# A change to a kernel

A Trainium2 kernel in raw Bass for eight cores. Each change is traced through the code before it is run; then its result is given, and at the end why.

## The inputs

From the reference program:

~~~python
kernel_name = 'mk_seq_postln_d1_jaxref_1024_821260'
def setup_inputs(seed: int = 0):
    np.random.seed(seed)
    _w = jnp.asarray
    def _L0_attn_setup():
        import jax, jax.numpy as jnp
        import numpy as np
        from math import sqrt
        DIM, RANK, NHEADS = (1024, 64, 16)
        B, T = (2, 2048)
        key = jax.random.key(seed)
        kx, kq, kk, kv = jax.random.split(key, 4)
        QK_a = sqrt(6.0 / (RANK + DIM))
        VO_a = sqrt(6.0 / (NHEADS * DIM + DIM))
        x = jax.random.normal(kx, (B, T, DIM), dtype=jnp.float32)
        Q = jax.random.uniform(kq, (NHEADS, RANK, DIM), jnp.float32, -QK_a, QK_a)
        K = jax.random.uniform(kk, (NHEADS, RANK, DIM), jnp.float32, -QK_a, QK_a)
        VO = jax.random.uniform(kv, (NHEADS, DIM, DIM), jnp.float32, -VO_a, VO_a)
        return {'x': x, 'Q': Q, 'K': K, 'VO': VO}
    _L0_attn_in = _L0_attn_setup()
    def _L0_ffn_setup():
        import jax, jax.numpy as jnp
        import numpy as np
        D_MODEL, D_FF, RANK = (1024, 4096, 256)
        B, S = (4, 4096)
        key = jax.random.key(seed)
        ks = jax.random.split(key, 7)
        return {'x': jax.random.normal(ks[0], (B, S, D_MODEL), dtype=jnp.float32), 'U1': jax.random.normal(ks[1], (D_MODEL, RANK), dtype=jnp.float32) * 0.02, 'V1': jax.random.normal(ks[2], (RANK, D_FF), dtype=jnp.float32) * 0.02, 'b1': jnp.zeros((D_FF,), dtype=jnp.float32), 'U2': jax.random.normal(ks[3], (D_FF, RANK), dtype=jnp.float32) * 0.02, 'V2': jax.random.normal(ks[4], (RANK, D_MODEL), dtype=jnp.float32) * 0.02, 'b2': jnp.zeros((D_MODEL,), dtype=jnp.float32)}
    _L0_ffn_in = _L0_ffn_setup()
    _d = {
        "L0_attn_x": _L0_attn_in["x"],
        "L0_attn_Q": _L0_attn_in["Q"],
        "L0_attn_K": _L0_attn_in["K"],
        "L0_attn_VO": _L0_attn_in["VO"],
        "L0_ffn_U1": _L0_ffn_in["U1"],
        "L0_ffn_V1": _L0_ffn_in["V1"],
        "L0_ffn_b1": _L0_ffn_in["b1"],
        "L0_ffn_U2": _L0_ffn_in["U2"],
        "L0_ffn_V2": _L0_ffn_in["V2"],
        "L0_ffn_b2": _L0_ffn_in["b2"],
    }
    _x0 = _d["L0_attn_x"]
    _d["L0_attn_x"] = jax.random.normal(jax.random.fold_in(jax.random.key(seed), 1), (4, 4096, 1024), dtype=_x0.dtype)
    del _x0
    return _d
~~~

## The kernel

This version passes the check below. Parts that the changes do not touch are left out, as marked.

~~~python
import contextlib
import numpy as np
import concourse.bass as bass
import concourse.mybir as mybir
from concourse.bass_utils import run_bass_kernel_spmd
F32 = mybir.dt.float32
BF = mybir.dt.bfloat16
ACT = mybir.ActivationFunctionType
ALU = mybir.AluOpType
D = 1024
T = 4096
TQ = 2048
NH = 16
R = 64
NB = 4
TB = 512
NTT = TB // 128
NUC = T // 128
NDC = D // 128
DFF = 4096
RK = 256
NFT = DFF // 128
EPS = 1e-5
# ... lines 24 to 30 stand in the diff
    x = nc.dram_tensor("x", [T, D], F32, kind="ExternalInput").ap()
    q_in = nc.dram_tensor("q", [NH, R, D], F32, kind="ExternalInput").ap()
    k_in = nc.dram_tensor("k", [NH, R, D], F32, kind="ExternalInput").ap()
    vo_in = nc.dram_tensor("vo", [NH, D, D], F32, kind="ExternalInput").ap()
    u1_in = nc.dram_tensor("u1", [D, RK], F32, kind="ExternalInput").ap()
    v1_in = nc.dram_tensor("v1", [RK, DFF], F32, kind="ExternalInput").ap()
    b1_in = nc.dram_tensor("b1", [DFF], F32, kind="ExternalInput").ap()
    u2_in = nc.dram_tensor("u2", [DFF, RK], F32, kind="ExternalInput").ap()
    v2_in = nc.dram_tensor("v2", [RK, D], F32, kind="ExternalInput").ap()
# ... lines 40 to 82 stand in the diff
        s_idn = sem("s_idn")
        s_kld = [sem(f"s_kld{i}") for i in range(4)]
        s_qld = [sem(f"s_qld{i}") for i in range(4)]
        s_xld = [sem(f"s_xld{i}") for i in range(8)]
        s_tp = sem("s_tp")
        s_tpe = sem("s_tpe")
# ... lines 89 to 94 stand in the diff
        s_nM = sem("s_nM")
        s_f = sem("s_f")
        s_ex = sem("s_ex")
# ... lines 98 to 104 stand in the diff
        s_vol = [sem("s_vol0"), sem("s_vol1")]
        s_vog = sem("s_vog")
        s_voe = sem("s_voe")
        s_xa = [sem(f"s_xa{tt}") for tt in range(NTT)]
# ... lines 109 to 111 left out
        s_eps1 = sem("s_eps1")
        s_rs1 = sem("s_rs1")
        s_h1 = sem("s_h1")
# ... lines 115 to 124 stand in the diff
        s_pve = sem("s_pve")
        s_hm = sem("s_hm")
        s_gl = sem("s_gl")
# ... lines 128 to 135 left out
        s_nmr = sem("s_nmr")
        s_o3 = sem("s_o3")
        s_y = [sem(f"s_y{b}") for b in range(NB)]
# ... lines 139 to 145 stand in the diff
            vo_sb = vo_t.ap()
            pT = [sb("pT0", [128, NDC * TB], BF), sb("pT1", [128, NDC * TB], BF)]
            att = sb("att", [128, NTT * D], F32)
            nm = [sb("nm0", [128, NST], F32), sb("nm1", [128, NST], F32)]
            nM = sb("nM", [128, NST], F32)
            f0 = sb("f0", [128, NST], F32)
            z = [sb("z0", [128, NST], F32), sb("z1", [128, NST], F32)]
            Z = sb("Z", [128, NST], F32)
            rz = sb("rz", [128, NST], F32)
            h1b = sb("h1b", [128, D], BF)
            b1sb = sb("b1sb", [128, NFT], F32)
            bst = sb("bst", [128, 24], F32)
            mv = sb("mv", [128, 8], F32)
# ... lines 159 to 172 stand in the diff
            NHC = 6
            Hc = [x_tok.ap()[:, 22528 + 512 * i:22528 + 512 * (i + 1)] for i in range(NHC)]
            p1 = [x_tok.ap()[:, 25600 + 1024 * i:25600 + 1024 * (i + 1)] for i in range(2)]
            q2 = [x_tok.ap()[:, 27648 + 1024 * i:27648 + 1024 * (i + 1)] for i in range(2)]
            def vo_step(m, s):
                return (0, 1, 0, 1, 2, 3, 2, 3)[s], (0, 0, 1, 1, 1, 1, 0, 0)[s] ^ (m % 2)
            idn = sb("idn", [128, 128], BF)
            wst = [ET[0].ap()[:, 0:8192], ET[0].ap()[:, 8192:16384]]
            xT = [ET[1].ap()[:, i * 4096:(i + 1) * 4096] for i in range(4)]
            xT.append(att.ap()[:, 0:2048].bitcast(BF))
            slot = [att.ap()[:, 2048 + 256 * i:2048 + 256 * (i + 1)].bitcast(BF)
                    for i in range(NSL)]
            def wT(kind, pr):
                if kind == "K":
                    return vo_sb[:, pr * D:(pr + 1) * D]
                return pT[pr // 4].ap()[:, (pr % 4) * D:(pr % 4 + 1) * D]
            def res(b, tt):
                if b == 3:
                    return att.ap()[:, tt * D:(tt + 1) * D]
# ... lines 192 to 199 stand in the diff
            pv = [stH.enter_context(nc.psum_tensor(f"pv{i}", [128, 512], F32))
                  for i in range(2)]
            pst = [ps_sc.ap()[:, i * 512:(i + 1) * 512].bitcast(BF) for i in range(4)]
# ... lines 203 to 212 stand in the diff
                a = att.ap()[:, tt * D:(tt + 1) * D]
                e.tensor_scalar(a, a, mv.ap()[:, 2 * tt:2 * tt + 1], rstd.ap()[:, tt:tt + 1],
                                ALU.subtract, ALU.mult).then_inc(s_h1, 1)
                e.wait_ge(s_h1, k + 1)
                if b < NB - 1:
                    if k >= 1:
                        e.wait_ge(s_hbst, 16 * k)
                    e.tensor_copy(h1b.ap()[:, :], a).then_inc(s_h1b, 1)
                else:
                    e.wait_ge(s_attg, 8 * NM)
                    e.tensor_copy(h1b3[:, tt * D:(tt + 1) * D], a).then_inc(s_h1b, 1)
            def tensor_a(e):
                def burst(q):
                    hd, tt, half = q // 8, (q % 8) // 2, q % 2
                    if q % 8 == 0:
                        e.wait_ge(s_hld[hd % 2], 64 * (hd // 2 + 1))
                    if q >= 1:
                        e.wait_ge(s_ex, q)
                    else:
                        e.wait_ge(s_tpe, len(tile_no))
                    for c in range(2):
                        for hf in range(2):
                            r0 = 64 * hf
                            mm = e.matmul(
                                ps_sc.ap()[:, hf * 1024 + c * 512:hf * 1024 + c * 512 + 512],
                                xqh[hd % 2].ap()[r0:r0 + 64, tt * 128:(tt + 1) * 128],
                                xkh[hd % 2].ap()[r0:r0 + 64,
                                                 half * 1024 + c * 512:
                                                 half * 1024 + c * 512 + 512],
                                start=True, stop=True)
                            if c == 1:
                                mm.then_inc(s_sc, 1)
# ... lines 245 to 262 stand in the diff
                    tt, eh = vo_step(m, s)
                    w = vo_sb if m < NM - 1 else vo_last
                    if s == 0:
                        e.wait_ge(s_pTe, 8 * (m + 1))
                    if s in (0, 2):
                        if m < NM - 1:
# ... lines 269 to 273 left out
                    for dc in range(NDC):
                        v0 = (eh * NDC + dc) * 512
                        mm = e.matmul(pv[vi % 2].ap()[:, 0:512],
                                      pT[m % 2].ap()[:, dc * 512 + tt * 128:
                                                     dc * 512 + (tt + 1) * 128],
                                      w[:, v0:v0 + 512],
                                      start=(dc == 0), stop=(dc == NDC - 1))
                        if dc == NDC - 1:
                            mm.then_inc(s_vog, 1)
                def transpose_tile(t):
                    n, kind, i = tile_no[t], t[0], t[1]
# ... lines 285 to 287 left out
                    else:
                        e.wait_ge((s_kld if kind == "k" else s_qld)[i // 2], 16)
                        src, col = wst[0 if kind == "k" else 1], i * D
                    if n >= 4:
                        e.wait_ge(s_tpe, n - 3)
                    for dc in range(NDC):
                        tp = e.transpose(pst[n % 4][:, dc * 128:(dc + 1) * 128],
                                         src[:, col + dc * 128:col + (dc + 1) * 128],
                                         idn.ap()[:, :])
                        if dc == NDC - 1:
                            tp.then_inc(s_tp, 1)
                def project(t):
                    n, (kind, i, pr) = proj_no[t], t
                    e.wait_ge(s_tpe, max(tile_no["x", 4 * i + 3], tile_no[kind.lower(), pr]) + 1)
                    if n >= 4:
                        e.wait_ge(s_pje, n - 3)
                    for dc in range(NDC):
                        mm = e.matmul(pp[n % 4].ap()[:, 0:512],
                                      wT(kind, pr)[:, dc * 128:(dc + 1) * 128],
                                      xT[i % NXT][:, dc * 512:(dc + 1) * 512],
# ... lines 308 to 313 stand in the diff
                        transpose_tile(t)
                    elif t[0] == "B":
                        burst(t[1])
                    else:
                        project(t)
                for m in range(NM + 1):
                    for s in range(8):
                        if m < NM:
# ... lines 322 to 327 stand in the diff
                tensor_ffn(e)
            def tensor_ffn(e):
                def bank(n):
                    if n >= 2:
                        e.wait_ge(s_pve, n - 1)
                    else:
                        e.wait_ge(s_voe, 8 * NM - 1 + n)
# ... lines 335 to 341 stand in the diff
                        mm = e.matmul(o, U1sb.ap()[:, dc * RK + rt * 128:dc * RK + rt * 128 + 128],
                                      hT[b][:, dc * 512:(dc + 1) * 512],
                                      start=(dc == 0), stop=(dc == NDC - 1))
                        if dc == NDC - 1:
                            mm.then_inc(s_pvg, 1)
                def v1(F):
                    b, ft = F // NFT, F % NFT
                    if ft == 0:
                        e.wait_ge(s_pve, pv_no("u1", b, 1) + 1)
                        e.wait_ge(s_w[1], 16)
                    if ft == 16:
                        e.wait_ge(s_w[2], 16)
# ... lines 354 to 360 stand in the diff
                        mm = e.matmul(ps_sc.ap()[:, (F % 4) * 512:(F % 4) * 512 + 512],
                                      w[:, c:c + 128], p1[b % 2][:, rc * 512:(rc + 1) * 512],
                                      start=(rc == 0), stop=(rc == 1))
                        if rc == 1:
                            mm.then_inc(s_hm, 1)
                def u2(F):
# ... lines 367 to 388 stand in the diff
                                      V2sb.ap()[:, r2 * D + dh * 512:r2 * D + dh * 512 + 512],
# ... lines 390 to 395 stand in the diff
                    v1(F)
                for F in range(NB * NFT):
                    b, ft = F // NFT, F % NFT
                    if F + 3 < NB * NFT:
                        v1(F + 3)
# ... lines 401 to 406 stand in the diff
                    v2(NB - 1, i)
            def scalar_a(e):
                for t, n in tile_no.items():
                    kind, i = t
                    e.wait_ge(s_tp, n + 1)
                    if kind != "x":
                        e.copy(wT(kind.upper(), i), pst[n % 4]).then_inc(s_tpe, 1)
                    else:
                        c, j = i // 4, i % 4
                        if j == 0 and c >= NXT:
                            e.wait_ge(s_pj, last_use(c - NXT) + 1)
                        e.copy(xT[c % NXT].rearrange("p (dc t) -> p dc t", dc=NDC)[
# ... lines 419 to 429 stand in the diff
                        e.wait_ge(s_nM, n + 1)
# ... lines 431 to 438 stand in the diff
                        if m >= NH and 0 <= turn < 8:
                            b, tt = m // NH - 1, turn // 2
                            rows = slice(b * 512 + tt * 128, b * 512 + (tt + 1) * 128)
                            if turn % 2 == 0:
                                e.wait_ge(s_h1b, 4 * b + tt + 1)
                                e.dma_start(h1_d[rows, :], att.ap()[:, tt * D:(tt + 1) * D]
                                            ).then_inc(s_h1st, 16)
                                e.dma_start(hb_d[rows, :], h1b.ap()[:, :]
                                            ).then_inc(s_hbst, 16)
                            else:
                                e.wait_ge(s_h1st, 16 * (4 * b + tt + 1))
# ... lines 450 to 455 stand in the diff
                    ft = F % NFT
                    e.wait_ge(s_hm, F + 1)
                    if F >= NHC:
                        e.wait_ge(s_u2, 2 * (F - NHC + 1))
                    e.activation(Hc[F % NHC], ps_sc.ap()[:, (F % 4) * 512:(F % 4) * 512 + 512],
                                 ACT.Gelu_apprx_tanh, bias=b1sb.ap()[:, ft:ft + 1]
                                 ).then_inc(s_gl, 1)
                for tt in range(NTT):
                    e.wait_ge(s_nmr, tt + 1)
                    r = res(NB - 1, tt)
                    e.activation(r, r, ACT.Identity, bias=nmr.ap()[:, tt:tt + 1],
                                 scale=rstd.ap()[:, tt:tt + 1]).then_inc(s_o3, 1)
            def vector_a(e):
                def ln1_stats(b, s):
# ... lines 470 to 472 left out
                    e.bn_stats(bst.ap()[:, b0 + 6 * eh:b0 + 6 * eh + 6],
                               att.ap()[:, tt * D + eh * 512:tt * D + eh * 512 + 512]
# ... lines 475 to 481 left out
                def norm(n):
                    e.wait_ge(s_ex, 2 * n + 2)
                    e.scalar_tensor_tensor(st(Z, n), st(z[0], n), st(f0, n), st(z[1], n),
# ... lines 485 to 490 stand in the diff
                    e.tensor_reduce(st(nm[half], n), ps_sc.ap()[:, :],
                                    axis=mybir.AxisListType.X, op=ALU.max, negate=True
                                    ).then_inc(s_mx, 1)
# ... lines 494 to 513 stand in the diff
                    else:
                        e.tensor_copy(slot[n % NSL], pp[n % 4].ap()[:, 0:512]
                                      ).then_inc(s_pje, 1)
                for t in order:
                    if t[0] in "KQ":
                        projected(t)
                    elif t[0] == "B":
                        burst(t[1])
                for m in range(NM + 1):
                    for s in range(8):
                        if m < NM:
                            gi = 8 * m + s
                            e.wait_ge(s_attg, gi + 1)
                            if m >= 2 and s == 0:
                                e.wait_ge(s_vog, 8 * (m - 1))
                            e.tensor_copy(pT[m % 2].ap()[:, s * 512:(s + 1) * 512],
                                          pa[gi % 2].ap()[:, 0:512]).then_inc(s_pTe, 1)
                        if m >= 1:
# ... lines 532 to 537 left out
                            e.wait_ge(s_vog, vi + 1)
# ... lines 539 to 556 left out
            def vector_ffn(e):
                def u1_evict(b):
                    if b >= 2:
                        e.wait_ge(s_hm, NFT * (b - 1))
                    for rt in range(2):
                        n = pv_no("u1", b, rt)
                        e.wait_ge(s_pvg, n + 1)
                        e.tensor_copy(p1[b % 2][:, rt * 512:(rt + 1) * 512],
                                      pv[n % 2].ap()[:, 0:512]).then_inc(s_pve, 1)
                def q2_evict(b):
                    e.wait_ge(s_u2, 2 * NFT * (b + 1))
                    if b >= 2:
                        e.wait_ge(s_pvg, pv_no("v2", b - 2, 7) + 1)
                    for r2 in range(2):
                        e.tensor_copy(q2[b % 2][:, r2 * 512:(r2 + 1) * 512],
                                      pa[r2].ap()[:, 0:512]).then_inc(s_q2e, 1)
# ... lines 573 to 578 left out
                def v2_evict(b):
                    e.wait_ge(s_hres, 4 * (b + 1))
                    for i in range(8):
# ... lines 582 to 585 left out
                        e.wait_ge(s_pvg, n + 1)
                        e.tensor_tensor(r, pv[n % 2].ap()[:, 0:512], r, ALU.add
                                        ).then_inc(s_pve, 1)
                        e.wait_ge(s_pve, n + 1)
                        b0 = 12 * (tt % 2)
                        e.bn_stats(bst.ap()[:, b0 + 6 * dh:b0 + 6 * dh + 6], r).then_inc(s_bn2, 1)
                        if dh == 1:
# ... lines 593 to 595 left out
                            if tt >= 1 and b < NB - 1:
                                norm2(b, tt - 1)
                    if b < NB - 1:
                        norm2(b, 3)
                u1_evict(0)
                for tt in range(NTT):
                    ln1_normalise(e, NB - 1, tt)
                for b in range(NB):
                    if b >= 1:
# ... lines 605 to 610 stand in the diff
                v2_evict(NB - 1)
            def sync_a(e):
                def load_head(hd):
                    b, h = hd // NH, hd % NH
                    pr, hh = h // 2, h % 2
                    if hd >= 2:
# ... lines 617 to 627 stand in the diff
                                    ).then_inc(s_hld[hd % 2], 16)
# ... lines 629 to 634 stand in the diff
                    for tt in range(NTT):
# ... lines 636 to 668 stand in the diff
                                ).then_inc(s_hrl[b % 2], 16)
# ... lines 670 to 681 stand in the diff
                            e.wait_ge(s_o, 4 * b + tt + 1)
                        else:
# ... lines 684 to 689 left out
                for b in range(NB):
                    e.wait_ge(s_y[b], 64)
            def gpsimd_a(e):
# ... lines 693 to 715 left out
                def add_b2(b):
                    if b < NB - 1:
                        e.wait_ge(s_hrl[b % 2], 16 * (b // 2 + 1))
                    for tt in range(NTT):
                        if b == NB - 1:
                            e.wait_ge(s_h1b, 4 * b + tt + 1)
# ... lines 722 to 728 left out
                def load_w(k, src_t, i, done):
                    e.dma_start(wst[k][:, i * 2 * D:(i + 1) * 2 * D].rearrange(
                        "p (pr d) -> p pr d", pr=2),
                        src_t.rearrange("h r d -> (h r) d")[i * 256:(i + 1) * 256, :].rearrange(
                            "(pr p) d -> p pr d", p=128)).then_inc(done[i], 16)
                load_x(0)
                e.memset(idn.ap()[:, :], 1.0).then_inc(s_one, 1)
                e.wait_ge(s_one, 1)
                e.affine_select(idn.ap()[:, :], idn.ap()[:, :], [[1, 128]], ALU.is_equal, 0.0,
# ... lines 738 to 742 left out
                    load_w(1, q_in, i, s_qld)
                for i in range(2, 8):
# ... lines 745 to 760 stand in the diff
                    e.dma_start(
                        w[:, eh * 4096:(eh + 1) * 4096].rearrange("p (dc e) -> p dc e", dc=NDC),
                        vo_in[m % NH, :, eh * 512:(eh + 1) * 512].rearrange(
                            "(dc p) e -> p dc e", p=128)).then_inc(done[eh], 16)
                load_vo(0, 0, vo_sb, s_vod)
                load_vo(0, 1, vo_sb, s_vod)
                for m in range(1, NM - 1):
# ... lines 768 to 772 left out
                    e.wait_ge(s_vog, 8 * (m - 1) + 6)
                    load_vo(m, m % 2, vo_sb, s_vod)
                    if ln:
                        root1(b, 2)
                    e.wait_ge(s_vog, 8 * (m - 1) + 8)
                    load_vo(m, 1 - m % 2, vo_sb, s_vod)
                    if ln:
                        root1(b, 3)
                e.wait_ge(s_sc, 2 * NQ)
# ... lines 782 to 792 stand in the diff
                load_vo(NM - 1, 0, vo_last, s_vol)
                e.dma_start(V1a.rearrange("p (rc f) -> p rc f", rc=2),
                            v1_in[:, 0:2048].rearrange("(rc p) f -> p rc f", p=128)
                            ).then_inc(s_w[1], 16)
                e.wait_ge(s_attg, 8 * NM)
                e.dma_start(V1b.rearrange("p (rc f) -> p rc f", rc=2),
                            v1_in[:, 2048:4096].rearrange("(rc p) f -> p rc f", p=128)
                            ).then_inc(s_w[2], 16)
                e.dma_start(b2row, b2_in.rearrange("(o d) -> o d", o=1).to_broadcast([128, D])
                            ).then_inc(s_b2, 16)
                for tt in range(NTT):
                    root1(NB - 1, tt)
# ... lines 805 to 807 left out
                for tt in range(NTT):
# ... lines 809 to 822 left out
def kernel(L0_attn_x, L0_attn_Q, L0_attn_K, L0_attn_VO,
           L0_ffn_U1, L0_ffn_V1, L0_ffn_b1, L0_ffn_U2, L0_ffn_V2, L0_ffn_b2):
    xs = np.ascontiguousarray(np.asarray(L0_attn_x, dtype=np.float32))
    Q = np.ascontiguousarray(np.asarray(L0_attn_Q, dtype=np.float32))
    K = np.ascontiguousarray(np.asarray(L0_attn_K, dtype=np.float32))
# ... lines 828 to 852 left out
~~~

## The check

Each version is built for the chip and then run in the instruction-level simulator with its race detector on. The run must end, and the outputs must be finite and agree with the reference within bounds. A version can fail by a data race, a semaphore race, a deadlock, NaN or inf, wrong values, a read of memory that it has not written, or a refusal by the build. The simulator fills memory that was never written with NaN and refuses most reads of bytes that still belong to an earlier tile. The race detector takes semaphore waits and drains, with what follows from them, as order. Queue order serves between TensorE's matmuls and transposes, except in the row-tile case below; on another engine it does not order a compute instruction's write after an earlier compute instruction's read, whatever the distance. It also counts as data races, when nothing orders them, two engines on one PSUM bank and 32-partition quadrant, reads included; two matmuls from different row tiles of one tiling mode into one bank and quadrant; and two Pool instructions in which different Q7 cores both read or both write the same 16 partitions, the cores being counted from each operand's start partition. A wait on an engine's compute instruction covers its earlier compute instructions. Most reads of SBUF or PSUM bytes last written under another tensor's name are refused, padding included.

## Change 1, to the kernel above

~~~diff
--- before.py
+++ after.py
@@ -24,7 +24,7 @@
 QK_SCALE = 1.0 / 32.0
 NM = NB * NH
 NQ = 8 * NM
-LEAD = 11
+LEAD = 10
 NST = 16
 def build_nc():
     nc = bass.Bass("TRN2", target_bir_lowering=False)
@@ -40,43 +40,62 @@
     b2_in = nc.dram_tensor("b2", [D], F32, kind="ExternalInput").ap()
     xk_d = nc.dram_tensor("xk_d", [NH // 2, 2, 128, T // 2], BF, kind="Internal").ap()
     xq_d = nc.dram_tensor("xq_d", [NH // 2, 128, TQ], BF, kind="Internal").ap()
+    et_d = nc.dram_tensor("et_d", [2, NTT, 128, T // 2], BF, kind="Internal").ap()
     h1_d = nc.dram_tensor("h1_d", [TQ, D], F32, kind="Internal").ap()
     hb_d = nc.dram_tensor("hb_d", [TQ, D], BF, kind="Internal").ap()
     y = nc.dram_tensor("y", [TQ, D], F32, kind="ExternalOutput").ap()
     sem = nc.alloc_semaphore
     with contextlib.ExitStack() as stA:
         x_tok = stA.enter_context(nc.sbuf_tensor("x_tok", [128, NUC * D], BF))
-        order = []
-        order += [("x", j) for j in range(4)]
+        order = [("x", j) for j in range(4)] + [("k", 0), ("k", 1)]
         for pr in range(8):
-            order += [("k", pr), ("K", 0, pr)]
+            order += [("K", 0, pr)]
+            order += [("k", pr + 2)] if pr < 6 else []
         order += [("x", 4 + j) for j in range(4)]
-        order += [("K", 1, pr) for pr in range(8)]
         for pr in range(8):
-            order += [("q", pr), ("Q", 0, pr), ("Q", 1, pr)]
-        order += [("x", 8 + j) for j in range(4)]
+            order += [("K", 1, pr)]
+            order += [("q", (pr - 1) // 2)] if pr in (1, 3, 5) else []
         for pr in range(8):
-            order += [("K", 2, pr), ("Q", 2, pr)]
-            if pr >= 4:
-                order += [("x", 8 + pr)]
-        for i in range(3, 8):
-            order += [("K", i, 0)]
-            if i < 7:
-                order += [("x", 4 * (i + 1) + j) for j in range(4)]
-        n_early = len(order)
-        order += [("K", i, pr) for pr in range(1, 8) for i in range(3, 8)]
-        order += [("Q", 3, pr) for pr in range(8)]
+            order += [("Q", 0, pr), ("Q", 1, pr)]
+            order += [("q", pr + 3)] if pr < 5 else []
+            order += [("x", 8 + pr - 4)] if pr >= 4 else []
+        for pr in range(8):
+            order += [("K", 2, pr), ("x", 12 + pr), ("Q", 2, pr)]
+        rest = [("K", i, pr) for pr in range(1, 8) for i in range(3, 8)]
+        rest += [("Q", 3, pr) for pr in range(8)]
+        fill = [("K", 3, 0), ("K", 4, 0)] + rest[:2]
+        order += [fill[0], ("x", 20), ("x", 21), fill[1], ("x", 22), ("x", 23),
+                  fill[2], ("x", 24), ("x", 25), ("K", 5, 0), ("x", 26), ("x", 27),
+                  fill[3], ("x", 28), ("x", 29), ("K", 6, 0), ("x", 30), ("x", 31)]
+        rest = rest[2:]
+        order += [rest[0], rest[5], ("K", 7, 0)]
+        rest = rest[1:5] + rest[6:]
+        n_early = len([t for t in order if t[0] in "KQ"])
         late = []
-        for j, t in enumerate(order[n_early:]):
-            if j >= 6 and (j - 6) % 3 == 0 and (j - 6) // 3 < LEAD:
-                late.append(("B", (j - 6) // 3))
+        for j, t in enumerate(rest):
+            if j >= 5 and (j - 5) % 3 == 0 and (j - 5) // 3 < LEAD:
+                late.append(("B", (j - 5) // 3))
             late.append(t)
-        order = order[:n_early] + late
+        order = order + late
         tile_no = {t: n for n, t in enumerate(t for t in order if t[0] in "kqx")}
         proj_no = {t: n for n, t in enumerate(t for t in order if t[0] in "KQ")}
         NPJ = len(proj_no)
         NSL = 8
         NXT = 5
+        def stored(e, n):
+            if n < n_early:
+                e.wait_ge(s_sl[n % NSL], 16 * (n // NSL + 1))
+            else:
+                first = n_early + (n % NSL - n_early) % NSL
+                e.wait_ge(s_sw[n % NSL], 16 * ((n - first) // NSL + 1))
+        def store(e, t):
+            n, (kind, i, pr) = proj_no[t], t
+            e.wait_ge(s_pje, n + 1)
+            if kind == "K":
+                dst = xk_d[pr, i // 4, :, (i % 4) * 512:(i % 4 + 1) * 512]
+            else:
+                dst = xq_d[pr, :, i * 512:(i + 1) * 512]
+            return dst
         def last_use(i):
             return max(n for t, n in proj_no.items() if t[1] == i)
         s_one = sem("s_one")
@@ -89,6 +108,7 @@
         s_pj = sem("s_pj")
         s_pje = sem("s_pje")
         s_sl = [sem(f"s_sl{i}") for i in range(NSL)]
+        s_sw = [sem(f"s_sw{i}") for i in range(NSL)]
         s_hld = [sem("s_hld0"), sem("s_hld1")]
         s_sc = sem("s_sc")
         s_mx = sem("s_mx")
@@ -98,7 +118,12 @@
         s_rs = sem("s_rs")
         s_Z = sem("s_Z")
         s_rz = sem("s_rz")
-        s_tr = [sem("s_tr0"), sem("s_tr1")]
+        s_tb = [sem("s_tb0"), sem("s_tb1")]
+        s_ts = [sem("s_ts0"), sem("s_ts1")]
+        s_sh = [[sem(f"s_sh{k}{tt}") for tt in range(NTT)] for k in range(2)]
+        s_hrw = [sem(f"s_hrw{b}") for b in range(3)]
+        s_htp = sem("s_htp")
+        s_hte = sem("s_hte")
         s_attg = sem("s_attg")
         s_pTe = sem("s_pTe")
         s_vod = [sem("s_vod0"), sem("s_vod1")]
@@ -115,10 +140,10 @@
         s_h1b = sem("s_h1b")
         s_h1st = sem("s_h1st")
         s_hbst = sem("s_hbst")
-        s_w = [sem(n) for n in ("s_wU1", "s_wV1a", "s_wV1b", "s_wU2a", "s_wU2b", "s_wV2")]
+        s_w = [sem(n) for n in ("s_wU1", "s_wV1a", "s_wV1b", "s_wU2a", "s_wU2b", "s_wU2c",
+                                 "s_wU2d", "s_wV2")]
         s_b1 = sem("s_b1")
         s_b2 = sem("s_b2")
-        s_hT = [sem(f"s_hT{b}") for b in range(NB)]
         s_hrl = [sem("s_hrl0"), sem("s_hrl1")]
         s_hres = sem("s_hres")
         s_pvg = sem("s_pvg")
@@ -139,7 +164,8 @@
         with contextlib.ExitStack() as stH:
             sb = lambda name, shape, dt: stH.enter_context(nc.sbuf_tensor(name, shape, dt))
             ET = [sb("ET0", [128, NUC * TB], BF), sb("ET1", [128, NUC * TB], BF)]
-            Es = [sb("Es0", [128, T], BF), sb("Es1", [128, T], BF)]
+            Es = [sb("Es0", [128, T // 2], BF), sb("Es1", [128, T // 2], BF)]
+            Et = [sb("Et0", [128, T // 2], BF), sb("Et1", [128, T // 2], BF)]
             xkh = [sb("xkh0", [128, T // 2], BF), sb("xkh1", [128, T // 2], BF)]
             xqh = [sb("xqh0", [128, TB], BF), sb("xqh1", [128, TB], BF)]
             vo_t = sb("vo_sb", [128, 2 * NDC * 512], BF)
@@ -159,14 +185,16 @@
             rstd = sb("rstd", [128, 4], F32)
             negh = sb("negh", [128, 1], F32)
             nmr = sb("nmr", [128, 4], F32)
-            U2sb = [Es[0], Es[1]]
+            U2sb = [Es[0], Es[1], Et[0], Et[1]]
             U1sb, V2sb = xkh[0], xkh[1]
             vo_last = ET[0].ap()[:, 0:8192]
             hT = [ET[0].ap()[:, 8192:12288], ET[1].ap()[:, 0:4096],
                   ET[1].ap()[:, 4096:8192], ET[1].ap()[:, 8192:12288]]
             V1a = ET[0].ap()[:, 12288:16384]
             V1b = x_tok.ap()[:, 0:4096]
-            h1b3 = ET[1].ap()[:, 12288:16384]
+            h1row = [vo_sb[:, 0:4096], vo_sb[:, 4096:8192], pT[0].ap()[:, :],
+                     ET[1].ap()[:, 12288:16384]]
+            h1b3 = h1row[3]
             hres = [x_tok.ap()[:, 4096:4096 + 8192].bitcast(F32),
                     x_tok.ap()[:, 12288:12288 + 8192].bitcast(F32)]
             b2row = x_tok.ap()[:, 20480:20480 + 2048].bitcast(F32)
@@ -192,8 +220,10 @@
                 return hres[b % 2][:, tt * D:(tt + 1) * D]
             def pv_no(kind, b, i):
                 if kind == "u1":
-                    return (0, 2, 4, 14)[b] + i
-                return (6, 16, 24, 32)[b] + i
+                    return (0, 2, 8, 18)[b] + i
+                if kind == "t3":
+                    return 4 + i
+                return (10, 20, 28, 36)[b] + i
             ps_sc = stH.enter_context(nc.psum_tensor("ps_sc", [128, 2048], F32))
             pa = [stH.enter_context(nc.psum_tensor(f"pa{i}", [128, 512], F32))
                   for i in range(2)]
@@ -203,10 +233,14 @@
             pp = [pa[0], pa[1], pv[0], pv[1]]
             def st(t, n):
                 return t.ap()[:, n % NST:n % NST + 1]
-            def es_half(n, half):
-                return Es[n % 2].ap().rearrange("p (hf u) -> p hf u", hf=2)[
-                    :, :, half * 1024:(half + 1) * 1024]
-            sc_view = ps_sc.ap().rearrange("p (hf u) -> p hf u", hf=2)
+            def tiles_of(w):
+                return w.rearrange("p (dc t) -> p dc t", dc=NDC)
+            def key_chunk(JJ):
+                half, J = JJ // 16, JJ % 16
+                return 16 * (J // 8) + 8 * half + J % 8
+            def et_chunk(hd, JJ):
+                return ET[hd % 2].ap().rearrange("p (ti J q) -> p ti J q", J=NUC, q=32)[
+                    :, :, JJ, :]
             def ln1_normalise(e, b, tt):
                 k = 4 * b + tt
                 e.wait_ge(s_rs1, k + 1)
@@ -245,18 +279,20 @@
                 def att_group(m, s):
                     gi = 8 * m + s
                     if s == 0:
-                        e.wait_ge(s_tr[0], 32 * (2 * m + 2))
-                        e.wait_ge(s_tr[1], 32 * (2 * m + 2))
+                        for half in range(2):
+                            for tt in range(NTT):
+                                e.wait_ge(s_sh[half][tt], 64 * (m + 1))
                     if gi >= 2:
                         e.wait_ge(s_pTe, gi - 1)
                     else:
                         e.wait_ge(s_pje, NPJ)
-                    for uc in range(NUC):
-                        mm = e.matmul(pa[gi % 2].ap()[:, 0:512],
-                                      x_tok.ap()[:, uc * D + s * 128:uc * D + (s + 1) * 128],
-                                      ET[m % 2].ap()[:, uc * 512:(uc + 1) * 512],
-                                      start=(uc == 0), stop=(uc == NUC - 1))
-                        if uc == NUC - 1:
+                    for JJ in range(NUC):
+                        x0 = key_chunk(JJ) * D + s * 128
+                        mm = e.matmul(pa[gi % 2].ap()[:, 0:512].rearrange(
+                                          "p (ti q) -> p ti q", q=32),
+                                      x_tok.ap()[:, x0:x0 + 128], et_chunk(m, JJ),
+                                      start=(JJ == 0), stop=(JJ == NUC - 1))
+                        if JJ == NUC - 1:
                             mm.then_inc(s_attg, 1)
                 def vo_group(m, s):
                     vi = 8 * m + s
@@ -308,6 +344,20 @@
                                       start=(dc == 0), stop=(dc == NDC - 1))
                         if dc == NDC - 1:
                             mm.then_inc(s_pj, 1)
+                def h1_tile(k):
+                    b, tt = k // 4, k % 4
+                    if tt == 0:
+                        e.wait_ge(s_hrw[b], 16)
+                    if k >= 4:
+                        e.wait_ge(s_hte, k - 3)
+                    else:
+                        e.wait_ge(s_ex, NQ)
+                    for dc in range(NDC):
+                        tp = e.transpose(pst[k % 4][:, dc * 128:(dc + 1) * 128],
+                                         h1row[b][:, tt * D + dc * 128:tt * D + dc * 128 + 128],
+                                         idn.ap()[:, :])
+                        if dc == NDC - 1:
+                            tp.then_inc(s_htp, 1)
                 e.wait_ge(s_idn, 1)
                 for t in order:
                     if t[0] in "kqx":
@@ -322,6 +372,9 @@
                             att_group(m, s)
                         if m >= 1:
                             vo_group(m - 1, s)
+                        if m == NM and s >= 3:
+                            for k in range(2 * (s - 3), 12 if s == 7 else 2 * (s - 2)):
+                                h1_tile(k)
                         q = 8 * m + s + LEAD
                         if q < NQ:
                             burst(q)
@@ -335,7 +388,10 @@
                     return pv[n % 2].ap()[:, 0:512]
                 def u1(b, rt):
                     if rt == 0:
-                        e.wait_ge(s_hT[b], 64 if b == 3 else 16)
+                        if b < 3:
+                            e.wait_ge(s_hte, 4 * b + 4)
+                        else:
+                            e.wait_ge(s_pve, pv_no("t3", 3, 3) + 1)
                         e.wait_ge(s_w[0], 16)
                     o = bank(pv_no("u1", b, rt))
                     for dc in range(NDC):
@@ -354,7 +410,7 @@
                     if F >= 4:
                         e.wait_ge(s_gl, F - 3)
                     else:
-                        e.wait_ge(s_ex, NQ)
+                        e.wait_ge(s_hte, 12)
                     w = V1a if ft < 16 else V1b
                     for rc in range(2):
                         c = rc * 2048 + (ft % 16) * 128
@@ -367,22 +423,22 @@
                     b, ft = F // NFT, F % NFT
                     if ft == 0:
                         if b == 0:
-                            e.wait_ge(s_w[3], 16)
-                            e.wait_ge(s_w[4], 16)
+                            for k in range(4):
+                                e.wait_ge(s_w[3 + k], 16)
                             e.wait_ge(s_pTe, 8 * NM)
                         else:
                             e.wait_ge(s_q2e, 2 * b)
                     e.wait_ge(s_gl, F + 1)
                     for r2 in range(2):
-                        c = (ft % 16) * RK + r2 * 128
-                        e.matmul(pa[r2].ap()[:, 0:512], U2sb[ft // 16].ap()[:, c:c + 128],
+                        c = (ft % 8) * RK + r2 * 128
+                        e.matmul(pa[r2].ap()[:, 0:512], U2sb[ft // 8].ap()[:, c:c + 128],
                                  Hc[F % NHC], start=(ft == 0), stop=(ft == NFT - 1)
                                  ).then_inc(s_u2, 1)
                 def v2(b, i):
                     tt, dh = i // 2, i % 2
                     if i == 0:
                         e.wait_ge(s_q2e, 2 * (b + 1))
-                        e.wait_ge(s_w[5], 16)
+                        e.wait_ge(s_w[7], 16)
                     o = bank(pv_no("v2", b, i))
                     for r2 in range(2):
                         mm = e.matmul(o, q2[b % 2][:, r2 * 512 + tt * 128:r2 * 512 + tt * 128 + 128],
@@ -390,6 +446,16 @@
                                       start=(r2 == 0), stop=(r2 == 1))
                         if r2 == 1:
                             mm.then_inc(s_pvg, 1)
+                def h1_tile3(tt):
+                    n = pv_no("t3", 3, tt)
+                    e.wait_ge(s_h1b, 4 * (NB - 1) + tt + 1)
+                    o = bank(n).bitcast(BF)
+                    for dc in range(NDC):
+                        tp = e.transpose(o[:, dc * 128:(dc + 1) * 128],
+                                         h1b3[:, tt * D + dc * 128:tt * D + dc * 128 + 128],
+                                         idn.ap()[:, :])
+                        if dc == NDC - 1:
+                            tp.then_inc(s_pvg, 1)
                 u1(0, 0)
                 u1(0, 1)
                 for F in range(3):
@@ -401,6 +467,8 @@
                     u2(F)
                     if b < NB - 1 and ft in (4, 6):
                         u1(b + 1, (ft - 4) // 2)
+                    if b == 0 and ft in (20, 22, 24, 26):
+                        h1_tile3((ft - 20) // 2)
                     if b >= 1 and ft >= 10 and ft % 2 == 0 and ft < 26:
                         v2(b - 1, (ft - 10) // 2)
                 for i in range(8):
@@ -419,11 +487,16 @@
                                    :, :, j * 128:(j + 1) * 128],
                                pst[n % 4].rearrange("p (dc t) -> p dc t", dc=NDC)
                                ).then_inc(s_tpe, 1)
+                def store_blocks(n, half):
+                    e.wait_ge(s_tb[half], n + 1)
+                    if n >= NTT:
+                        e.wait_ge(s_sh[half][n % NTT], 64 * (n // NTT))
+                    e.dma_start(et_d[half, n % NTT], Et[half].ap()[:, :]).then_inc(s_ts[half], 16)
                 for q in range(NQ):
                     n, half = q // 2, q % 2
+                    if n >= 1:
+                        e.wait_ge(s_tb[half], n)
                     if half == 0:
-                        if n >= 2:
-                            e.wait_ge(s_tr[n % 2], 32 * (n // 2))
                         e.wait_ge(s_mx, q + 1)
                         bias = st(nm[0], n)
                     else:
@@ -431,8 +504,14 @@
                         e.activation(st(f0, n), st(nm[0], n), ACT.Exp, bias=st(nM, n),
                                      scale=-1.0).then_inc(s_f, 1)
                         bias = st(nM, n)
-                    e.activation(es_half(n, half), sc_view, ACT.Exp, bias=bias,
+                    e.activation(Es[half].ap()[:, :], ps_sc.ap()[:, :], ACT.Exp, bias=bias,
                                  accum_out=st(z[half], n)).then_inc(s_ex, 1)
+                    if half == 1:
+                        store_blocks(n, 0)
+                    elif n >= 1:
+                        store_blocks(n - 1, 1)
+                    if q == NQ - 1:
+                        store_blocks(n, 1)
                     if q >= LEAD:
                         m, s = (q - LEAD) // 8, (q - LEAD) % 8
                         turn = 8 * (m % NH) + s - 3
@@ -450,6 +529,10 @@
                                 nxt = slice((b + 1) * 512 + tt * 128, (b + 1) * 512 + (tt + 1) * 128)
                                 e.dma_start(att.ap()[:, tt * D:(tt + 1) * D], x[nxt, :]
                                             ).then_inc(s_xa[tt], 16)
+                for k in range(12):
+                    e.wait_ge(s_htp, k + 1)
+                    e.copy(tiles_of(hT[k // 4])[:, :, (k % 4) * 128:(k % 4 + 1) * 128],
+                           tiles_of(pst[k % 4])).then_inc(s_hte, 1)
                 e.wait_ge(s_b1, 16)
                 e.wait_ge(s_attg, 8 * NM)
                 for F in range(NB * NFT):
@@ -485,6 +568,13 @@
                                            ALU.mult, ALU.add).then_inc(s_Z, 1)
                     e.wait_ge(s_Z, n + 1)
                     e.reciprocal(st(rz, n), st(Z, n)).then_inc(s_rz, 1)
+                def transpose_half(n, half):
+                    if n >= 1:
+                        e.wait_ge(s_ts[half], 16 * n)
+                    e.transpose(
+                        Et[half].ap().rearrange("p (j J q) -> p j J q", j=4, q=32),
+                        Es[half].ap().rearrange("p (J j k) -> p j J k", j=4, k=32)
+                    ).then_inc(s_tb[half], 1)
                 def burst(q):
                     n, half = q // 2, q % 2
                     e.wait_ge(s_sc, 2 * (q + 1))
@@ -494,20 +584,24 @@
                     if half == 0:
                         if n >= 1:
                             norm(n - 1)
+                            transpose_half(n - 1, 1)
                     else:
                         e.wait_ge(s_mx, q + 1)
                         e.tensor_tensor(st(nM, n), st(nm[0], n), st(nm[1], n), ALU.min
                                         ).then_inc(s_nM, 1)
                         e.wait_ge(s_f, n + 1)
-                        e.tensor_scalar(es_half(n, 0), es_half(n, 0), st(f0, n), None,
+                        e.tensor_scalar(Es[0].ap()[:, :], Es[0].ap()[:, :], st(f0, n), None,
                                         ALU.mult).then_inc(s_rs, 1)
+                        e.wait_ge(s_rs, n + 1)
+                        transpose_half(n, 0)
                         if q == NQ - 1:
                             norm(n)
+                            transpose_half(n, 1)
                 def projected(t):
                     n = proj_no[t]
                     e.wait_ge(s_pj, n + 1)
                     if n >= NSL:
-                        e.wait_ge(s_sl[n % NSL], 16 * (n // NSL))
+                        stored(e, n - NSL)
                     if t[0] == "K":
                         e.tensor_scalar_mul(slot[n % NSL], pp[n % 4].ap()[:, 0:512], QK_SCALE
                                             ).then_inc(s_pje, 1)
@@ -605,6 +699,13 @@
                         q2_evict(b - 1)
                     if b < NB - 1:
                         u1_evict(b + 1)
+                    if b == 0:
+                        for tt in range(NTT):
+                            n = pv_no("t3", 3, tt)
+                            e.wait_ge(s_pvg, n + 1)
+                            e.tensor_copy(tiles_of(hT[3])[:, :, tt * 128:(tt + 1) * 128],
+                                          tiles_of(pv[n % 2].ap()[:, 0:512].bitcast(BF))
+                                          ).then_inc(s_pve, 1)
                     if b >= 1:
                         v2_evict(b - 1)
                 q2_evict(NB - 1)
@@ -617,11 +718,10 @@
                         e.wait_ge(s_sc, 16 * (hd - 1))
                     if hd == 0:
                         for t in [("K", i, 0) for i in range(8)] + [("Q", 0, 0)]:
-                            n = proj_no[t]
-                            e.wait_ge(s_sl[n % NSL], 16 * (n // NSL + 1))
+                            stored(e, proj_no[t])
                     if hd == 2:
-                        for k in range(NSL):
-                            e.wait_ge(s_sl[k], 16 * NPJ // NSL)
+                        for n in range(NPJ - NSL, NPJ):
+                            stored(e, n)
                     for hf in range(2):
                         e.dma_start(xkh[hd % 2].ap()[hf * 64:hf * 64 + 64, :],
                                     xk_d[pr, hf, hh * 64:hh * 64 + 64, :]
@@ -629,6 +729,9 @@
                         e.dma_start(xqh[hd % 2].ap()[hf * 64:hf * 64 + 64, :],
                                     xq_d[pr, hh * 64:hh * 64 + 64, b * 512:(b + 1) * 512]
                                     ).then_inc(s_hld[hd % 2], 16)
+                for t, n in proj_no.items():
+                    if n < n_early:
+                        e.dma_start(store(e, t), slot[n % NSL]).then_inc(s_sl[n % NSL], 16)
                 load_head(0)
                 load_head(1)
                 for hd in range(NM):
@@ -636,33 +739,34 @@
                         n = 4 * hd + tt
                         if tt == 0 and hd >= 2:
                             e.wait_ge(s_attg, 8 * (hd - 1))
-                        e.wait_ge(s_rs, n + 1)
-                        e.wait_ge(s_ex, 2 * n + 2)
                         if n == 0:
                             e.wait_ge(s_tp, max(tile_no.values()) + 1)
                         if n == 4:
                             e.wait_ge(s_pj, NPJ)
-                        for hf in range(2):
-                            e.dma_start_transpose(
-                                ET[hd % 2].ap().rearrange("p (uc t) -> p uc t", uc=NUC)[
-                                    :, hf * 16:(hf + 1) * 16, tt * 128:(tt + 1) * 128],
-                                Es[n % 2].ap()[:, hf * 2048:(hf + 1) * 2048]
-                            ).then_inc(s_tr[n % 2], 16)
+                        for half in range(2):
+                            e.wait_ge(s_ts[half], 16 * (n + 1))
+                            rows = et_d[half, tt].rearrange("(i k) (j f) -> j k i f", i=4, j=4)
+                            for j in range(4):
+                                e.dma_start(
+                                    ET[hd % 2].ap()[32 * j:32 * (j + 1), :].rearrange(
+                                        "p (ti h f) -> p ti h f", ti=16, h=2)[
+                                        :, 4 * tt:4 * tt + 4, half, :],
+                                    rows[j]).then_inc(s_sh[half][tt], 16)
+                        if n == 4:
+                            load_head(2)
                     if hd == 1:
                         for tt in range(NTT):
                             e.dma_start(att.ap()[:, tt * D:(tt + 1) * D],
                                         x[tt * 128:(tt + 1) * 128, :]).then_inc(s_xa[tt], 16)
-                    if hd + 2 < NM:
+                    if 0 < hd < NM - 2:
                         load_head(hd + 2)
-                e.wait_ge(s_attg, 8 * (NM - 1))
-                def load_hT(b):
+                e.wait_ge(s_vog, 8 * (NM - 1))
+                for b in range(NB - 1):
                     e.wait_ge(s_hbst, 64 * (b + 1))
-                    e.dma_start_transpose(hT[b].rearrange("p (dc t) -> p dc t", dc=NDC),
-                                          hb_d[b * 512:(b + 1) * 512, :]).then_inc(s_hT[b], 16)
-                load_hT(0)
+                    e.dma_start(h1row[b].rearrange("p (tt d) -> p tt d", tt=NTT),
+                                hb_d[b * 512:(b + 1) * 512, :].rearrange("(tt p) d -> p tt d", p=128)
+                                ).then_inc(s_hrw[b], 16)
                 e.wait_ge(s_attg, 8 * NM)
-                load_hT(1)
-                load_hT(2)
                 def load_res(b):
                     e.dma_start(hres[b % 2].rearrange("p (tt d) -> p tt d", tt=NTT),
                                 h1_d[b * 512:(b + 1) * 512, :].rearrange("(tt p) d -> p tt d", p=128)
@@ -670,12 +774,6 @@
                 e.wait_ge(s_h1st, 64 * (NB - 1))
                 load_res(0)
                 load_res(1)
-                for tt in range(NTT):
-                    e.wait_ge(s_h1b, 4 * (NB - 1) + tt + 1)
-                    e.dma_start_transpose(
-                        hT[3].rearrange("p (dc t) -> p dc t", dc=NDC)[
-                            :, :, tt * 128:(tt + 1) * 128],
-                        h1b3[:, tt * D:(tt + 1) * D]).then_inc(s_hT[3], 16)
                 for b in range(NB):
                     for tt in range(NTT):
                         if b < NB - 1:
@@ -745,16 +843,11 @@
                     load_x(i)
                 e.memset(negh.ap()[:, :], -0.5).then_inc(s_cst, 1)
                 e.wait_ge(s_cst, 1)
-                for (kind, i, pr), n in proj_no.items():
-                    e.wait_ge(s_pje, n + 1)
-                    if kind == "K":
-                        dst = xk_d[pr, i // 4, :, (i % 4) * 512:(i % 4 + 1) * 512]
-                    else:
-                        dst = xq_d[pr, :, i * 512:(i + 1) * 512]
-                    e.dma_start(dst, slot[n % NSL]).then_inc(s_sl[n % NSL], 16)
-                for k in range(NSL):
-                    e.wait_ge(s_sl[k], 16 * NPJ // NSL)
+                for t, n in proj_no.items():
+                    if n >= n_early:
+                        e.dma_start(store(e, t), slot[n % NSL]).then_inc(s_sw[n % NSL], 16)
                 e.wait_ge(s_pj, NPJ)
+                e.wait_ge(s_attg, 3)
                 e.dma_start(b1sb.ap(), b1_in.rearrange("(ft p) -> p ft", p=128),
                             allow_slow_non_contiguous=True).then_inc(s_b1, 16)
                 def load_vo(m, eh, w, done):
@@ -782,11 +875,14 @@
                 e.dma_start(U1sb.ap().rearrange("p (dc r) -> p dc r", dc=NDC),
                             u1_in.rearrange("(dc p) r -> p dc r", p=128)).then_inc(s_w[0], 16)
                 e.dma_start(V2sb.ap().rearrange("p (rc d) -> p rc d", rc=2),
-                            v2_in.rearrange("(rc p) d -> p rc d", p=128)).then_inc(s_w[5], 16)
-                for k in range(2):
-                    e.wait_ge(s_tr[k], 32 * 2 * NM)
-                    e.dma_start(U2sb[k].ap().rearrange("p (fc r) -> p fc r", fc=16),
-                                u2_in[k * 2048:(k + 1) * 2048, :].rearrange(
+                            v2_in.rearrange("(rc p) d -> p rc d", p=128)).then_inc(s_w[7], 16)
+                for k in range(4):
+                    if k < 2:
+                        e.wait_ge(s_tb[k], 4 * NM)
+                    else:
+                        e.wait_ge(s_ts[k - 2], 16 * 4 * NM)
+                    e.dma_start(U2sb[k].ap().rearrange("p (fc r) -> p fc r", fc=8),
+                                u2_in[k * 1024:(k + 1) * 1024, :].rearrange(
                                     "(fc p) r -> p fc r", p=128)).then_inc(s_w[3 + k], 16)
                 e.wait_ge(s_attg, 8 * (NM - 1))
                 load_vo(NM - 1, 1, vo_last, s_vol)
~~~

### Trace

1. Hunks in order.
- LEAD 11→10; DRAM `et_d`; `order` rebuilt; `stored`/`store` helpers; `n_early`.
- Semaphores: `s_sw`, `s_tb`, `s_ts`, `s_sh`, `s_hrw`, `s_htp`, `s_hte` in; `s_tr`, `s_hT` out; `s_w` grows to 8.
- `Es` halves to 2048 columns and `Et` is added. `U2sb` has four pieces, `h1row` is new, `pv_no` is renumbered.
- `key_chunk`/`et_chunk`; `att_group`; `h1_tile`, `h1_tile3`; waits in `u1`, `v1`, `u2`, `v2`.
- Scalar: `store_blocks`, Es writes, hT copies. Vector: `transpose_half`, `stored`, t3 eviction.
- Sync: early slot stores, `et_d`→ET loads, `load_head(2)` moved, `hb_d`→`h1row`. Gpsimd: late stores, `s_attg` 3, U2 loads.

2. Order list. K/Q entries total 96. `rest` starts at 43, loses 2 to `fill` and then K(5,1) and K(5,2), leaving 39, so `n_early`=57 and K(7,0) is n=56. Bursts go in at j=5,8,...,32, which is ten, equal to LEAD. x12..x19 come from the K2 loop, so K(3,0) and K(4,0) have their tiles; x20..23 precede K(5,0), x24..27 precede K(6,0), x28..31 precede K(7,0). q0..2 come in the K1 loop and q3..7 in the Q0 loop, each before its Q. With NXT=5, chunk 5 waits for `last_use(0)`=Q(0,7), chunk 6 for Q(1,7), chunk 7 for Q(2,7), all issued earlier. No cycle.

3. Slots. Does splitting stores over two queues mix counts? Sync alone raises `s_sl` for n<57, gpsimd alone raises `s_sw`. For n=57, `first`=57 and the wait is 16; for n=95 (slot 7), first=63, wait 16*5=80, matching n=63,71,79,87,95. Vector waits `stored(e, n - NSL)` before reusing a slot, so one DMA per semaphore is in flight. `load_head(0)` needs only n≤56; `load_head(2)` waits for n=88..95, which chains to every earlier store. This closes.

4. Layout. The Vector transpose works in 32×32 blocks: Es[32i+q, 128J+32j+k] goes to Et[32i+k, 512j+32J+q]. `rows` is (j k i f) with f=512; the destination is ET[32j+k, (4tt+i)*1024 + half*512 + 32J+q]. `et_chunk` reads ti, JJ=16half+J, q: the query is 32ti+q. The score column 128J+32j+k with hf=J//8 is key 2048hf+1024half+128(J%8)+32j+k, x chunk 16hf+8half+J%8, which is `key_chunk`. At JJ=0, 15, 31 the chunks are 0, 23, 31. The output view (ti q) gives natural query columns. Both transpose APs have three free dims, are bf16, and lie in SBUF. All 16384 ET columns are written per head.

5. Es/Et handshakes. Scalar writes Es[half] for n after `s_tb[half]`≥n. Vector scales Es[0] after `s_f`, a Scalar instruction later than the half-0 exp, then waits `s_rs` before transposing. Half 1 is transposed after `norm`, which waits `s_ex` 2n+2. Et is rewritten only after `s_ts[half]`≥16n. `et_d` is rewritten only after `s_sh[half][n%4]`≥64*(n//4); sync reads it after `s_ts`≥16(n+1). Each group of four loads is waited on at the full 64, and the next group cannot begin before that. The Trainium skill's DMA page warns about two in-flight DMAs sharing one semaphore: only full group totals are waited on here. Closed.

6. Does LEAD=10 still feed `att_group`? Before att(m,0), bursts reach q=8m+9 (for m=63 they end at NQ-1). The last block, n=4m+3 half 1, is transposed inside Vector burst 8m+8 and stored by Scalar at q=8m+8; for m=63 both happen at q=NQ-1. That is enough. `store_blocks(4hd,0)` at q=8hd+1 waits for head hd-1's load, which waits `s_attg`≥8(hd-2); that burst follows att(hd-2,7), so heads up to hd-3 are done. No cycle.

7. Does Scalar's `s_h1b` wait trap Vector? With LEAD=10 an even turn falls at an odd q (8m+13 for s=3). Vector's next burst is even and needs only `s_ex` already given; the one after needs `s_f`. Earlier the very next burst needed it, so the new parity is looser. Vector's lines for normalisation are left out, but their step numbering does not use anything changed here.

8. `load_head(2)` after n=4: that needs burst 10, issued after att(0,0), which needs only head 0. Burst 16 then finds it. `load_head(hd+2)` for hd=1..61 gives heads 3..63; burst 8(hd+2) falls at (m=hd, s=6), after att(hd,0), which needs the same sync loop, so sync moves on to the load. The att loads at hd=1 follow the slot waits and `s_pj` NPJ, so no slot or `xT[4]` byte is still in use. `wst` is released by the `s_tp` wait at n=0, and ET[1]'s xT by `s_pj` at n=4. Gpsimd's `s_attg` 3 is met by att(0,2), which needs nothing from vo loads.

9. h1 rows. Sync writes vo_sb and pT[0] after `s_vog`≥8*63: m=62, the last user of both, is done; m=63 uses pT[1] and `vo_last`. Tiles run k=0..11 at s=3..7. The first four wait `s_ex` NQ, later ones `s_hte` k-3; `v1` waits `s_hte` 12, so no bank is shared by two engines. Scalar copies to hT[0..2] only after `s_htp`, which follows every att group on TensorE, so ET reads are over. hT[0] at ET[0] 8192..12287 misses `vo_last` and V1a. The bf16 transposes fill aligned pairs of one bank, as the PSUM page wants.

10. FFN banks. Tensor order is u1 0,1; 2,3; t3 4..7; u1 8,9; v2 10..17; 18,19; 20..27; 28..35; 36..43. Vector evicts in that order, with t3 after `u1_evict(1)`. `h1_tile3` waits `s_h1b` 13..16, produced before it; `u1(3,0)` waits `s_pve`≥8.

11. U2. Es pieces wait `s_tb`≥256, Et pieces `s_ts`≥4096. Each holds 1024 rows as eight 256-column blocks, matching `ft // 8` and `ft % 8`. `s_w[3..6]` and `s_w[7]` agree on both sides. SBUF is unchanged: Es+Et is 16 KiB, as the two old Es were.

12. No fault was found. The riskiest new access is the `et_d`/Et reuse across three engines, closed by `e.wait_ge(s_ts[half], 16 * n)` and `e.wait_ge(s_sh[half][n % NTT], 64 * (n // NTT))`. The remaining doubt is the multi-dim Vector transpose in the builder and the omitted lines. The forecast is a pass.

Verdict before the run: it passes the check (chance of passing: 83 in 100).

### Result

The version passed the check. It also gave the right result on a Trainium2 chip.

## Why change 1 passed

A near version failed with a semaphore race:

~~~text
SemaphoreRace: Activation (I-27199) waits for semaphore $152 s_sh0 >= 64, which can be met by SP (I-38795) (incremented it to 16), SP (I-38796) (incremented it to 32), SP (I-38797) (incremented it to 48), SP (I-38798) (incremented it to 64) and also by SP (I-38825) (incremented it to 208), SP (I-38826) (incremented it to 224), SP (I-38827) (incremented it to 240), SP (I-38828) (incremented it to 256): on hardware the wait may pass after either.
~~~

From that version to this one (the hunks that bear on the fault; 3 others are left out):

~~~diff
--- before.py
+++ after.py
@@ -123,5 +121,5 @@
         s_tb = [sem("s_tb0"), sem("s_tb1")]
         s_ts = [sem("s_ts0"), sem("s_ts1")]
-        s_sh = [sem("s_sh0"), sem("s_sh1")]
+        s_sh = [[sem(f"s_sh{k}{tt}") for tt in range(NTT)] for k in range(2)]
         s_hrw = [sem(f"s_hrw{b}") for b in range(3)]
         s_htp = sem("s_htp")
@@ -282,6 +280,7 @@
                     gi = 8 * m + s
                     if s == 0:
-                        e.wait_ge(s_sh[0], NSH * 16 * 4 * (m + 1))
-                        e.wait_ge(s_sh[1], NSH * 16 * 4 * (m + 1))
+                        for half in range(2):
+                            for tt in range(NTT):
+                                e.wait_ge(s_sh[half][tt], 64 * (m + 1))
                     if gi >= 2:
                         e.wait_ge(s_pTe, gi - 1)
@@ -491,7 +490,7 @@
                 def store_blocks(n, half):
                     e.wait_ge(s_tb[half], n + 1)
-                    if n >= NSD:
-                        e.wait_ge(s_sh[half], NSH * 16 * (n - NSD + 1))
-                    e.dma_start(et_d[half, n % NSD], Et[half].ap()[:, :]).then_inc(s_ts[half], 16)
+                    if n >= NTT:
+                        e.wait_ge(s_sh[half][n % NTT], 64 * (n // NTT))
+                    e.dma_start(et_d[half, n % NTT], Et[half].ap()[:, :]).then_inc(s_ts[half], 16)
                 for q in range(NQ):
                     n, half = q // 2, q % 2
@@ -753,5 +752,5 @@
                                         "p (ti h f) -> p ti h f", ti=16, h=2)[
                                         :, 4 * tt:4 * tt + 4, half, :],
-                                    rows[j]).then_inc(s_sh[half], 16)
+                                    rows[j]).then_inc(s_sh[half][tt], 16)
                         if n == 4:
                             load_head(2)
~~~

The likeliest break was reuse of `et_d`. Scalar may overwrite a slot only after SP's four loads have read it.

In the near version every tile of a half raised one semaphore. Its first wait, at n=NSD (not printed; 4 by the message's counts, which end at the fourth tile), was `NSH * 16 * (n - NSD + 1)` = 64. By then SP could have loads of tiles 0 to 3 in flight, sixteen DMAs and 256 counts on `s_sh0`. Nothing ordered tile 3's increments, 208 to 256 in the message, after the Activation wait for 64 or after the increments that it counted. That wait could therefore pass on later loads while tile 0 was still being read.

Here each half and tile has its own semaphore: `rows[j]).then_inc(s_sh[half][tt], 16)`, awaited by `e.wait_ge(s_sh[half][n % NTT], 64 * (n // NTT))`. The next group on that semaphore needs `e.wait_ge(s_ts[half], 16 * (n + 1))`, so it follows a store issued after the wait. Only four DMAs can be outstanding on it, and the wait asks for all their counts. `att_group` waits for all eight semaphores at `64 * (m + 1)`.

The deciding rule comes from the message. The Trainium skill's DMA page agrees: intermediate counts from DMAs in flight together do not show which bytes landed.

The trace in hindsight. Step 5 decided it: a full 64 per group, and no new group before it.

Step 7 is false at "needs only `s_ex` already given". That even burst also runs `transpose_half(n - 1, 1)`, which waits on `s_ts[1]`. For burst 8m+14 the value is 16*(4m+6); the store that completes it was issued at q=8m+12, so no deadlock follows.

Step 8 is false at "which needs only head 0": att(0,0) also has `e.wait_ge(s_pje, NPJ)`, which is 96. All projections precede it, so the conclusion stands.

Step 7 also leaned on left-out Vector lines. The pass settles step 12's doubt about the builder and the Vector transpose, and the chip run gave the right result.

To carry over. When DMA loads into or out of a reused buffer raise a semaphore that another engine awaits, check that no DMA of a later group can raise that semaphore until either the wait for the earlier group's full count has passed or the earlier group's increments have all been made. One semaphore per slot, with the next group chained behind that wait, gives this here.
